# A change to a kernel

A Trainium2 kernel in raw Bass. Each change is traced through the code before it is run; then its result is given, and at the end why.

## The reference

~~~python
import numpy as np
import jax
import jax.numpy as jnp
def _softmax(x, axis=-1):
    return jax.nn.softmax(x, axis=axis)
def _gelu(x):
    return jax.nn.gelu(x, approximate=True)
def _silu(x):
    return jax.nn.silu(x)
def _sigmoid(x):
    return jax.nn.sigmoid(x)
def _layernorm(x, axis=-1, eps=1e-05):
    m = jnp.mean(x, axis=axis, keepdims=True)
    v = jnp.var(x, axis=axis, keepdims=True)
    return (x - m) / jnp.sqrt(v + eps)
def _scatter_add(tgt, idx, src, axis=0):
    return tgt.at[idx].add(src)
def _segment_sum(src, seg, n):
    return jax.ops.segment_sum(src, seg, n)
kernel_name = 'mk_cond_seq_d1_seqx_r4_0f0baf'
def setup_inputs(seed: int=0):
    np.random.seed(seed)
    _w = jnp.asarray
    def _rec_inputs():
        import jax
        import jax.numpy as jnp
        _rk = jax.random.key(seed)
        x = -0.0003482 + 1 * jax.random.normal(jax.random.fold_in(_rk, 1), (2, 1024, 288), jnp.float32)
        _lenS = 1024 - jax.random.randint(jax.random.fold_in(_rk, 7), (2,), 0, max(1, 1024 // 4) + 1, jnp.int32)
        _lenS2 = 1024 - jax.random.randint(jax.random.fold_in(_rk, 8), (2,), 0, max(1, 1024 // 4) + 1, jnp.int32)
        cond_1152 = -0.00342701 + 1.00097 * jax.random.normal(jax.random.fold_in(_rk, 11), (2, 288), jnp.float32)
        return (x, cond_1152)
    x, cond_1152 = _rec_inputs()
    def _L0_cond_setup():
        import jax, jax.numpy as jnp
        import numpy as np
        B, T, D, H = (64, 64, 288, 16)
        HD = D // H
        EPS = 1e-06
        def _ln(x):
            mu = jnp.mean(x, axis=-1, keepdims=True)
            var = jnp.var(x, axis=-1, keepdims=True)
            return (x - mu) * jax.lax.rsqrt(var + EPS)
        def _modulate(x, shift, scale):
            return x * (1.0 + scale[:, None, :]) + shift[:, None, :]
        def _attn(x, Wq, Wk, Wv, Wp, bp):
            b, t, d = x.shape
            q = (x @ Wq).reshape(b, t, H, HD).transpose(0, 2, 1, 3)
            k = (x @ Wk).reshape(b, t, H, HD).transpose(0, 2, 1, 3)
            v = (x @ Wv).reshape(b, t, H, HD).transpose(0, 2, 1, 3)
            scores = jnp.einsum('bhqd,bhkd->bhqk', q, k) / np.sqrt(HD)
            mask = jnp.triu(jnp.ones((t, t), bool), k=1)
            scores = jnp.where(mask, -jnp.inf, scores)
            w = jax.nn.softmax(scores, axis=-1)
            ctx = jnp.einsum('bhqk,bhkd->bhqd', w, v).transpose(0, 2, 1, 3).reshape(b, t, d)
            return ctx @ Wp + bp
        def _mlp(x, W1, b1, W2, b2):
            return jax.nn.silu(x @ W1 + b1) @ W2 + b2
        key = jax.random.key(seed)
        ks = jax.random.split(key, 12)
        s = lambda fan_in: 1.0 / np.sqrt(fan_in)
        return {'x': jax.random.normal(ks[0], (B, T, D), jnp.float32), 'c': jax.random.normal(ks[1], (B, D), jnp.float32), 'Wq': jax.random.normal(ks[2], (D, D), jnp.float32) * s(D), 'Wk': jax.random.normal(ks[3], (D, D), jnp.float32) * s(D), 'Wv': jax.random.normal(ks[4], (D, D), jnp.float32) * s(D), 'Wp': jax.random.normal(ks[5], (D, D), jnp.float32) * s(D), 'bp': jnp.zeros((D,), jnp.float32), 'W1': jax.random.normal(ks[6], (D, 4 * D), jnp.float32) * s(D), 'b1': jnp.zeros((4 * D,), jnp.float32), 'W2': jax.random.normal(ks[7], (4 * D, D), jnp.float32) * s(4 * D), 'b2': jnp.zeros((D,), jnp.float32), 'Wa': jax.random.normal(ks[8], (D, 6 * D), jnp.float32) * s(D), 'ba': jnp.zeros((6 * D,), jnp.float32)}
    _L0_cond_all = _L0_cond_setup()
    _L0_cond_in = {k: v for k, v in _L0_cond_all.items() if k in ('Wq', 'Wk', 'Wv', 'Wp', 'bp', 'W1', 'b1', 'W2', 'b2', 'Wa', 'ba')}
    del _L0_cond_all
    return {'x': x, 'cond_1152': cond_1152, 'L0_cond_Wq': _L0_cond_in['Wq'], 'L0_cond_Wk': _L0_cond_in['Wk'], 'L0_cond_Wv': _L0_cond_in['Wv'], 'L0_cond_Wp': _L0_cond_in['Wp'], 'L0_cond_bp': _L0_cond_in['bp'], 'L0_cond_W1': _L0_cond_in['W1'], 'L0_cond_b1': _L0_cond_in['b1'], 'L0_cond_W2': _L0_cond_in['W2'], 'L0_cond_b2': _L0_cond_in['b2'], 'L0_cond_Wa': _L0_cond_in['Wa'], 'L0_cond_ba': _L0_cond_in['ba']}
def reference(x, cond_1152, L0_cond_Wq, L0_cond_Wk, L0_cond_Wv, L0_cond_Wp, L0_cond_bp, L0_cond_W1, L0_cond_b1, L0_cond_W2, L0_cond_b2, L0_cond_Wa, L0_cond_ba):
    import jax
    import jax.numpy as jnp
    def _L0_cond_ref(x, c, Wq, Wk, Wv, Wp, bp, W1, b1, W2, b2, Wa, ba):
        import jax, jax.numpy as jnp
        import numpy as np
        B, T, D, H = (64, 64, 288, 16)
        HD = D // H
        EPS = 1e-06
        def _ln(x):
            mu = jnp.mean(x, axis=-1, keepdims=True)
            var = jnp.var(x, axis=-1, keepdims=True)
            return (x - mu) * jax.lax.rsqrt(var + EPS)
        def _modulate(x, shift, scale):
            return x * (1.0 + scale[:, None, :]) + shift[:, None, :]
        def _attn(x, Wq, Wk, Wv, Wp, bp):
            b, t, d = x.shape
            q = (x @ Wq).reshape(b, t, H, HD).transpose(0, 2, 1, 3)
            k = (x @ Wk).reshape(b, t, H, HD).transpose(0, 2, 1, 3)
            v = (x @ Wv).reshape(b, t, H, HD).transpose(0, 2, 1, 3)
            scores = jnp.einsum('bhqd,bhkd->bhqk', q, k) / np.sqrt(HD)
            mask = jnp.triu(jnp.ones((t, t), bool), k=1)
            scores = jnp.where(mask, -jnp.inf, scores)
            w = jax.nn.softmax(scores, axis=-1)
            ctx = jnp.einsum('bhqk,bhkd->bhqd', w, v).transpose(0, 2, 1, 3).reshape(b, t, d)
            return ctx @ Wp + bp
        def _mlp(x, W1, b1, W2, b2):
            return jax.nn.silu(x @ W1 + b1) @ W2 + b2
        mod = jax.nn.silu(c) @ Wa + ba
        sh_msa, sc_msa, g_msa, sh_mlp, sc_mlp, g_mlp = jnp.split(mod, 6, axis=1)
        x = x + g_msa[:, None, :] * _attn(_modulate(_ln(x), sh_msa, sc_msa), Wq, Wk, Wv, Wp, bp)
        x = x + g_mlp[:, None, :] * _mlp(_modulate(_ln(x), sh_mlp, sc_mlp), W1, b1, W2, b2)
        return x
    x = _L0_cond_ref(x, cond_1152, L0_cond_Wq, L0_cond_Wk, L0_cond_Wv, L0_cond_Wp, L0_cond_bp, L0_cond_W1, L0_cond_b1, L0_cond_W2, L0_cond_b2, L0_cond_Wa, L0_cond_ba)
    return x
_drawn_inputs = setup_inputs
def setup_inputs(seed=0):
    import zlib
    import numpy as np
    out = dict(_drawn_inputs(seed))
    spreads = {'L0_cond_bp': (0.0, 0.1),
     'L0_cond_b1': (0.0, 0.1),
     'L0_cond_b2': (0.0, 0.1),
     'L0_cond_ba': (0.0, 0.1)}
    factors = {}
    for name, (base, spread) in spreads.items():
        noise = np.random.default_rng([zlib.crc32(name.encode()), seed]).standard_normal(out[name].shape)
        drawn = base * np.exp(spread * noise) if base else spread * noise
        out[name] = jnp.asarray(drawn.astype(out[name].dtype))
    for name, factor in factors.items():
        out[name] = (out[name] * factor).astype(out[name].dtype)
    return out
~~~

## The kernel

This version passes the check below. Parts that the changes do not touch are left out, as marked.

~~~python
import numpy as np
import concourse.bass as bass
from concourse import mybir
def conditioned_transformer_block(nc, x, cond, Wq, Wk, Wv, Wp, bp, W1, b1, W2, b2, Wa, ba, out):
    f32, f32r, bf16, f16 = mybir.dt.float32, mybir.dt.float32r, mybir.dt.bfloat16, mybir.dt.float16
    ALU, ACT, AX = mybir.AluOpType, mybir.ActivationFunctionType, mybir.AxisListType
    B, L, D = x.shape
    P = nc.NUM_PARTITIONS
    H = 16
    HD = D // H
    F = W1.shape[1]
    EPS = 1e-6
    SCALE = 1.0 / float(np.sqrt(HD))
    NEG = -1e30
    TILES = B * L // P
    TQ = L // P
    CHUNK = 512
    CT = CHUNK // P
    FULL = D // P
    REM = D - FULL * P
    XC = D + 2 * REM
    RR = 3 * REM
    RB = RR + 2
    MF = F // P
# ... lines 25 to 28 left out
    HEADS = B * H
    SR = 3 * HD
    SM = SR + 2
    VP = HD + 1
    KC = 96
    NK = D // KC
    GROUPS = [[0], [1, 7], [2, 6], [3, 5], [4]]
    GW = [sum(L - P * kt for kt in g) for g in GROUPS]
    GOFF = [sum(GW[:g]) for g in range(len(GROUPS))]
    NG = len(GROUPS)
    PCOLS = sum(GW)
    KOFF = {}
    for g, kts in enumerate(GROUPS):
        at = GOFF[g]
        for kt in kts:
# ... lines 44 to 58 stand in the diff
        size = int(np.prod(shape[1:])) * (2 if dt in (bf16, f16) else 4)
        where = cursor[0] if at is None else at[0]
        t = nc.alloc_sbuf_tensor_at(name, shape, dt, offset=where)
        (cursor if at is None else at)[0] = where + (size + 31 & ~31)
        return t
# ... lines 64 to 66 left out
    gate = place("gate", [P, B, 2, D], f32)
# ... lines 68 to 78 left out
    ident = place("ident", [P, P], f32)
# ... lines 80 to 85 left out
    res = place("res", [P, 2, D], f32)
# ... lines 87 to 93 left out
    wa_sb = place("wa_sb", [P, NK, 6 * D], f32, a1)
    c_t = place("c_t", [P, NK, B], f32, a1)
    sc_t = place("sc_t", [P, NK, B], f32, a1)
    sc_b = place("sc_b", [P, NK, B, P], f32, a1)
    a2 = [area]
    q_st = place("q_st", [P, 2, L], f32r, a2)
    k_st = place("k_st", [P, 2, L], f32r, a2)
    mneg = place("mneg", [P, 3, P], f32, a2)
# ... lines 102 to 108 left out
    w1_h = place("w1_h", [P, FULL, F], f32r, a3)
    w1_r = place("w1_r", [P, F], f32r, a3)
    w2_r = place("w2_r", [P, D], f32r, a3)
# ... lines 112 to 116 left out
    w2_h = place("w2_h", [P, MF, D], f32r, a3)
    w2_l = place("w2_l", [P, MF, D], f32r, a3)
    v_at = max(a1[0], a2[0], a3[0])
# ... lines 120 to 125 stand in the diff
    raw2b = place("raw2b", [P, D], f32, ar)
    hs = place("hs", [P, 3, CHUNK], f32, ar)
    V_HEADS_1 = -(-3 * F * 4 // (TQ * 3 * VP * 2))
    V_HEADS_2 = -(-(3 * F + MF * D + D) * 4 // (TQ * 3 * VP * 2))
    assert V_HEADS_2 <= HEADS - 3
    assert max(av[0], ar[0]) <= nc.sbuf_usable_end, (av[0], ar[0], nc.sbuf_usable_end)
    from contextlib import ExitStack
    with ExitStack() as ctx:
        ps = ctx.enter_context(nc.psum_tensor("ps", [P, 8, 512], f32))
# ... lines 135 to 141 stand in the diff
            "pool_made", "consts_made", "silu_c", "cond_rows", "mod_mm", "mod_ready", "gate_mm", "gate_ready"))
        bias_split, mod2_mm = sem("bias_split"), sem("mod2_mm")
        wqkv_hi, wqkv_split, wp_hi, wp_split, w1_hi, w1_split, w2_hi, w2_split = (sem(n) for n in (
            "wqkv_hi", "wqkv_split", "wp_hi", "wp_split", "w1_hi", "w1_split", "w2_hi", "w2_split"))
        ln_step, std_ready, mod_copied, xn_ready, t_ready, y_ready, xh_ready, xl_ready, xt_used = (sem(n) for n in (
            "ln_step", "std_ready", "mod_copied", "xn_ready", "t_ready", "y_ready", "xh_ready", "xl_ready", "xt_used"))
        qk_ready, qk_hi, qk_evac, v_ready, v_hi, v_evac, v_mid, v_split = (sem(n) for n in (
# ... lines 149 to 152 left out
        ones_ready, max_ready, max_used, mt_ready, mt_hi, mt_used, st_ready, exp_done = (sem(n) for n in (
            "ones_ready", "max_ready", "max_used", "mt_ready", "mt_hi", "mt_used", "st_ready", "exp_done"))
        lo_vector, lo_pool, pv_ready, pv_used, rden_ready, ctx_ready = (sem(n) for n in (
# ... lines 156 to 165 left out
        slot2 = ps[:, 0:2, :].rearrange("p a c -> p (a c)")
        slot1 = ps[:, 2, :]
        st_slot = [ps[:, 3:5, :].rearrange("p a c -> p (a c)"), ps[:, 5:7, :].rearrange("p a c -> p (a c)")]
# ... lines 169 to 176 stand in the diff
            cols = slice(GOFF[g], GOFF[g] + GW[g])
            w = pt[r][:, cols]
# ... lines 179 to 183 left out
        def stack(tensor, r):
            return tensor[64 * (r % 2):64 * (r % 2) + SM, r // 2, :]
        def load_weight(eng, dst, src, signal):
            n = src.shape[1]
            eng.dma_start(dst[:, 0:FULL, 0:n], src[0:FULL * P, :].rearrange("(k p) n -> p k n", p=P)).then_inc(signal, 16)
            for i in range(3):
                eng.dma_start(dst[i * REM:(i + 1) * REM, FULL, 0:n], src[FULL * P:D, :]).then_inc(signal, 16)
        def load_bias(eng, dst, src, signal):
            for i in range(2):
# ... lines 193 to 201 stand in the diff
            for c in range(TQ // CT):
                load_tokens(c)
            for i, w in enumerate((Wq, Wk, Wv)):
                load_weight(sp, raw[:, :, i * D:(i + 1) * D], w, wqkv_in)
# ... lines 206 to 216 left out
            def load_stacks(n, r):
                q, k = stack(q_st, r).bitcast(f32), stack(k_st, r).bitcast(f32)
                for part, (qe, ke) in enumerate(((0, 0), (1, 0), (0, 1))):
                    to = slice(part * HD, (part + 1) * HD)
                    sp.dma_start(q[to, :], qk_dram[qe, 0, bass.ds(n * HD, HD), :]).then_inc(stacks_in[r], 16)
                    sp.dma_start(k[to, :], qk_dram[ke, 1, bass.ds(n * HD, HD), :]).then_inc(stacks_in[r], 16)
            def maximum_rows(n, r):
                sp.wait_ge(mt_used, n + 1)
                for e in range(2):
                    sp.dma_start(stack(q_st, r)[SR + e:SR + e + 1, :].bitcast(f32),
# ... lines 227 to 234 stand in the diff
                    maximum_rows(n - 1, (r - 1) % 3)
                if not isinstance(n, int) or 2 <= n and n + 1 < HEADS:
                    sp.wait_ge(st_ready, count(NG * (n - 1)))
                    load_stacks(n + 1, (r + 1) % 3)
# ... lines 239 to 259 left out
        def _(pool):
# ... lines 261 to 272 left out
            then_made(nc.gpsimd.affine_select(out=mask_t[:], in_=mask_t[:], compare_op=ALU.is_ge, fill=NEG,
# ... lines 274 to 279 stand in the diff
                for k in range(FULL):
# ... lines 281 to 285 left out
            def lo_of_transposed(cc, ci, par):
                for k in range(3):
                    pool.wait_ge(xh_ready, 3 * cc + k + 1)
                    if k < FULL:
                        nc.gpsimd.tensor_tensor(xl[:, par, k, :], y[:, par, k, :], xh[:, par, k, :].bitcast(f32),
                                                ALU.subtract).then_inc(xl_ready, 1)
                    else:
                        rows = slice(2 * REM, RR)
                        pool.wait_ge(xl_ready, 3 * ci + k + XL_CREDIT)
                        nc.gpsimd.tensor_tensor(xr[rows, par, :], y[rows, par, k, :], xr[rows, par, :].bitcast(f32),
                                                ALU.subtract).then_inc(xl_ready, 1)
                pool.wait_ge(xl_ready, 3 * (ci + 1) + XL_CREDIT)
# ... lines 298 to 300 left out
            def pool_first(j, last):
                for par in range(2):
# ... lines 303 to 313 stand in the diff
                pool_first(j, False)
            pool_first(B - 1, True)
            def pool_lo(n, r, g):
                pool.wait_ge(exp_done, NG * n + g + 1)
                lo_part(nc.gpsimd, n, r, g).then_inc(lo_pool, 1)
# ... lines 319 to 325 stand in the diff
                    pool.wait_ge(rden_ready, m + 1)
# ... lines 327 to 353 stand in the diff
                    for m in range(MF):
# ... lines 355 to 367 left out
        def _(act):
# ... lines 369 to 373 left out
            def round_weight(loaded, value, hi_done, dst_h, dst_r, src, n, rows):
                act.wait_ge(loaded, value)
                nc.scalar.activation(dst_h[:, :, :], src[:, 0:FULL, 0:n], ACT.Copy).then_inc(hi_done, 1)
                nc.scalar.activation(dst_r[0:rows, :], src[0:rows, FULL, 0:n], ACT.Copy).then_inc(hi_done, 1)
            def standard_deviation(g, j):
                act.wait_ge(ln_step, LN_STEPS * g + LN_STEPS - 1)
                rows = bass.ds(TQ * j, TQ)
                nc.scalar.activation(lnv[:, 4, rows], lnv[:, 3, rows], ACT.Sqrt).then_inc(std_ready, 1)
            def hi_of_transposed(cc, par, from_psum=False):
                act.wait_ge(xt_used, cc - 2 + 1 + XT_CREDIT)
                for k in range(3):
                    if from_psum:
                        act.wait_ge(t_ready, 3 * cc + k + 1)
                    else:
                        act.wait_ge(y_ready, 3 * cc + k + 1 + Y_CREDIT)
# ... lines 389 to 397 stand in the diff
                    c = 2 * j + par
                    for m, rows in enumerate(QKP):
# ... lines 400 to 416 stand in the diff
                m = n - 1
                act.wait_ge(pv_ready, count(m - 2))
                for g in range(NG):
                    act.wait_ge(st_ready, NG * m + g + 1)
# ... lines 421 to 428 left out
            def context_rows(j, par):
                for t in range(CT):
                    row = ctx_sb[:, CT * par + t, bass.ds(j, 1), :]
# ... lines 432 to 451 stand in the diff
                for par in range(2):
                    c = 2 * j + par
                    for m in range(MF):
                        act.wait_ge(w1_ready, MF * c + m + 1)
                        act.wait_ge(hl_ready, MF * c + m - 3 + 1 + HS_CREDIT)
                        nc.scalar.activation(hs[:, m % 3, :], ps[:, 3 + m % 3, :], ACT.Silu).then_inc(h_ready, 1)
# ... lines 458 to 465 left out
        def _(dve):
            for signal, credit in ((y_ready, Y_CREDIT), (xl_ready, XL_CREDIT), (xt_used, XT_CREDIT), (v_evac, V_CREDIT),
                                   (v_split, VS_CREDIT), (res1_ready, WP_CREDIT), (x2_ready, RES_CREDIT),
                                   (x3_ready, RES_CREDIT), (h_ready, H_CREDIT), (hl_ready, HS_CREDIT), (res2_ready, W2_CREDIT)):
                dve.sem_inc(signal, credit)
# ... lines 471 to 476 stand in the diff
            last.then_inc(v_split, 1)
            def tile_statistics(g, j, ready):
                for t in range(TQ):
                    ready(t)
                    nc.vector.bn_stats(stats[:, bass.ds(TQ * j + t, 1), :].rearrange("p a c -> p (a c)"),
                                       x_sb[:, bass.ds(TQ * j + t, 1), :].rearrange("p a c -> p (a c)")).then_inc(ln_step, 1)
# ... lines 483 to 496 left out
            def inverse_deviations(g, j):
                dve.wait_ge(std_ready, g + 1)
                rows = bass.ds(TQ * j, TQ)
                nc.vector.reciprocal(lnv[:, 5, rows], lnv[:, 4, rows]).then_inc(ln_step, 1)
                dve.wait_ge(ln_step, LN_STEPS * (g + 1))
            def normalized_rows(j, par):
                for t in range(CT):
                    tile = TQ * j + CT * par + t
                    mean, rstd = lnv[:, 0, bass.ds(tile, 1)], lnv[:, 5, bass.ds(tile, 1)]
                    nc.vector.tensor_scalar(xn[:, par, t:t + 1, 0:D], x_sb[:, bass.ds(tile, 1), :], mean, rstd,
                                            ALU.subtract, ALU.mult).then_inc(xn_ready, 1)
                    nc.vector.tensor_scalar(xn[:, par, t, D:XC].rearrange("p (e c) -> p e c", e=2),
                                            x_sb[:, bass.ds(tile, 1), FULL * P:D].to_broadcast([P, 2, REM]), mean, rstd,
                                            ALU.subtract, ALU.mult).then_inc(xn_ready, 1)
            def transposed(cc, ci, par, kind):
                for k in range(3):
                    rows = slice(0, P) if k < FULL else slice(0, RR)
                    dve.wait_ge(t_ready, 3 * cc + k + 1)
                    dve.wait_ge(xl_ready, 3 * (ci - 2) + k + 1 + XL_CREDIT)
                    nc.vector.tensor_scalar(y[rows, par, k, :], ps[rows, k, :], mod_now[rows, k, kind + 1:kind + 2],
                                            mod_now[rows, k, kind:kind + 1], ALU.mult, ALU.add).then_inc(y_ready, 1)
            def modulation_of(j, kind, value):
                for rows, ks in ((slice(0, P), slice(0, FULL)), (slice(0, RR), slice(FULL, 3))):
                    nc.vector.tensor_copy(mod_now[rows, ks, kind:kind + 2],
                                          modv[rows, bass.ds(j, 1), ks, kind:kind + 2].rearrange("p a k g -> p (a k) g")).then_inc(mod_copied, 1)
                dve.wait_ge(mod_copied, value)
            def bias_rows(hi_done, dst_r, src):
# ... lines 524 to 531 stand in the diff
                        nc.vector.tensor_scalar(modv[rows, b, ks, first + 1], mod_ps[rows, ks, first + 1, b], 1.0, None,
                                                ALU.add).then_inc(signal, 1)
# ... lines 534 to 537 left out
            for k in range(NK):
# ... lines 539 to 550 stand in the diff
                    c = 2 * j + par
                    if par == 0 and not last:
                        for tokens_in in x_in[TQ // CT:]:
# ... lines 554 to 556 left out
                    for m, rows in enumerate(QKP):
# ... lines 558 to 567 stand in the diff
                        dve.wait_ge(v_hi, CT * c + t + 1)
                        dve.wait_ge(v_split, CT * c + t - 2 + 1 + VS_CREDIT + 1)
                        nc.vector.tensor_tensor(v_res[:, t % 2, :].rearrange("p (h d) -> p h d", h=H),
                                                ps[:, 3 + t, 0:D].rearrange("p (h d) -> p h d", h=H), v_part(j, par, t)(0),
                                                ALU.subtract).then_inc(v_evac, 1)
# ... lines 573 to 576 left out
            dve_first(B - 1, True)
# ... lines 578 to 584 stand in the diff
                dve.wait_ge(mt_ready, n + 1)
                nc.vector.tensor_copy(m_t[0:TQ, r, 0, :], slot1[0:TQ, 0:P]).then_inc(mt_hi, 1)
# ... lines 587 to 589 left out
            def vector_lo(n, r, g):
                dve.wait_ge(exp_done, NG * n + g + 1)
# ... lines 592 to 599 left out
            def dve_head(n, r):
                fixed = isinstance(n, int)
                for s, i in enumerate(ORDER):
                    if s == 0 and (not fixed or 1 <= n <= HEADS):
                        split_maximum(n - 1, (r - 1) % 3)
                    if not fixed or n < HEADS:
                        dve.wait_ge(max_ready, TQ * n + s + 1)
                        src = (slot2 if s % 2 == 0 else slot1)[:, 0:(i + 1) * P]
                        nc.vector.tensor_reduce(mneg[:, r, i:i + 1], src, axis=AX.X, op=ALU.max, negate=True).then_inc(max_used, 1)
                    if s in LO_VECTOR_AT and (not fixed or 2 <= n <= HEADS + 1):
                        vector_lo(n - 2, (r - 2) % 3, LO_VECTOR_AT[s])
                    if s == SUMS_AT and (not fixed or 3 <= n <= HEADS + 2):
                        sums(n - 3, r)
# ... lines 613 to 623 stand in the diff
            def context_lo(cc, par):
                for k in range(3):
                    dve.wait_ge(xh_ready, 3 * cc + k + 1)
                    if k < FULL:
                        nc.vector.tensor_tensor(xl[:, par, k, :], ps[:, k, :], xh[:, par, k, :].bitcast(f32),
                                                ALU.subtract).then_inc(y_ready, 1)
                    else:
                        rows = slice(2 * REM, RR)
                        nc.vector.tensor_tensor(xr[rows, par, :], ps[rows, k, :], xr[rows, par, :].bitcast(f32),
# ... lines 633 to 666 stand in the diff
                    if par == 0 and not last:
                        tile_statistics(B + j + 1, j + 1, lambda t: dve.wait_ge(x2_ready, TQ * (j + 1) + t + 1 + RES_CREDIT))
# ... lines 669 to 689 left out
            dve_mlp(B - 1, True)
# ... lines 691 to 699 stand in the diff
                            for kk in range(NK):
                                rows = KC + 1 if kk == 0 else KC
                                last = mm(ps[p0:p0 + cols, bank, at:at + B],
                                          wa_sb[0:rows, kk, group * D + k * P:group * D + k * P + cols],
                                          sc_t[0:rows, kk, :], start=kk == 0, stop=kk == NK - 1)
                return last
            def gate_products(b, i):
# ... lines 707 to 719 stand in the diff
                    cols = slice(k * P, (k + 1) * P) if k < FULL else slice(FULL * P, XC)
                    rows = P if k < FULL else RR
                    pe.wait_ge(y_ready, 3 * (cc - 1) + k + 1 + Y_CREDIT)
                    for t in range(CT):
                        last = nc.tensor.transpose(ps[0:rows, k, t * P:(t + 1) * P], xn[:, par, t, cols], ident[:])
                    last.then_inc(t_ready, 1)
# ... lines 726 to 742 left out
            def pe_first(j, last):
                for par in range(2):
                    c = 2 * j + par
                    pe.wait_ge(xl_ready, 3 * (c + 1) + XL_CREDIT)
                    for m, rows in enumerate(QKP):
                        if m < CT:
                            pe.wait_ge(v_evac, CT * (c - 1) + m + 1 + V_CREDIT)
# ... lines 750 to 757 stand in the diff
                    pe.wait_ge(v_ready, CT * (c + 1))
                    pe.sem_inc(xt_used, 1)
            with pe.Fori(0, B - 1) as j:
                pe_first(j, False)
# ... lines 762 to 770 stand in the diff
                if fixed and n == WARM_AT:
                    warm = v_sb[:, 0, :, :].rearrange("p k c -> p (k c)")
                    for _ in range(8):
                        mm(ps[:, 7, 0:TQ * 3 * VP], ident_b[:], warm, start=True, stop=True)
# ... lines 775 to 780 stand in the diff
                        pe.wait_ge(max_used, count(TQ * n + s - 1))
                        if s == 1:
                            pe.wait_ge(mt_used, n)
                        slot = slot2 if s % 2 == 0 else slot1
                        for c0 in range(0, (i + 1) * P, CHUNK):
# ... lines 786 to 808 stand in the diff
                if g == 0:
                    pe.wait_ge(m_rows[r], 2 * 16 * (k3 + 1))
                pe.wait_ge(exp_done, count(NG * n + g - 1))
# ... lines 812 to 821 left out
            def weighted_values(n, r, i):
# ... lines 823 to 834 left out
                if i == TQ - 1:
                    last.then_inc(pv_ready, 1)
            for n in range(FIRST):
                pe_head(n, n % 3, n // 3, n)
            with pe.Fori(0, (HEADS - FIRST) // LOOPED) as j:
                for i in range(LOOPED):
# ... lines 841 to 850 stand in the diff
                    c = 2 * j + par
                    pe.wait_ge(y_ready, 3 * (2 * B + c + 1) + Y_CREDIT)
                    for t in range(CT):
                        pe.wait_ge(res1_ready, CT * (c - 1) + t + 1 + WP_CREDIT)
                        tokens_first(ps[:, 3 + t, 0:D], wp_h, wp_l, wp_r, slice(0, D), par, t, RB).then_inc(wp_ready, 1)
# ... lines 856 to 907 left out
~~~

## The check

Each version is built for the chip and then run in the instruction-level simulator with its race detector on. The run must end, and the outputs must be finite and agree with the reference within bounds. A version can fail by a data race, a semaphore race, a deadlock, NaN or inf, wrong values, a read of memory that it has not written, or a refusal by the build. The simulator fills memory that was never written with NaN and refuses most reads of bytes that still belong to an earlier tile.

## Change 1, to the kernel above

~~~diff
--- before.py
+++ after.py
@@ -44,15 +44,17 @@
             KOFF[kt] = at
             at += L - P * kt
     ORDER = [7, 3, 6, 2, 5, 1, 4, 0]
-    VALUES_AT = [[0, 1, 2, 3, 4], [5, 6], [7], [], [], [], [], []]
-    SCORES_T_AT = {2: 0, 3: 1, 4: 2, 5: 3, 6: 4}
-    LO_VECTOR_AT, SUMS_AT = {1: 1, 3: 4}, 4
-    WARM_AT = 3
+    VALUES_AT = [[2, 3, 4], [5], [6, 7], [], [], [], [], []]
+    EARLY_VALUES = [0, 1]
+    SCORES_T_AT = [[], [], [0], [1], [2], [3], [4], []]
+    LO_VECTOR_AT, SUMS_AT = {1: 1}, 4
+    WARM_AT = 2
+    NEXT_AT = 2
     LN_STEPS = TQ + 8
     LOOPED = 6
     FIRST = HEADS % LOOPED + LOOPED
     GROUP_OF = {kt: g for g, kts in enumerate(GROUPS) for kt in kts}
-    VECTOR_LOS, POOL_LOS = [1, 4], [0, 2, 3]
+    VECTOR_LOS, POOL_LOS = [1], [0, 2, 3, 4]
     qk_dram = nc.dram_tensor("qk_scratch", [2, 2, B * D, L], f32).ap()
     cursor = [nc.sbuf_base + 63 & ~63]
     def place(name, shape, dt, at=None):
@@ -120,6 +122,7 @@
     av = [v_at]
     v_sb = place("v_sb", [P, HEADS, TQ, 3 * VP], bf16, av)
     v_res = place("v_res", [P, 2, D], f32, av)
+    ones = place("ones", [P, P], f32r, av)
     ar = [v_at]
     raw1 = place("raw1", [P, 3, F], f32, ar)
     raw2 = place("raw2", [P, MF, D], f32, ar)
@@ -135,7 +138,7 @@
         def sem(name):
             return ctx.enter_context(nc.semaphore(name))
         x_in = [sem(f"x_in{c}") for c in range(B * L // CHUNK)]
-        wa_rest_in = sem("wa_rest_in")
+        wa_rest_in, ones_in, mod2_ready = sem("wa_rest_in"), sem("ones_in"), sem("mod2_ready")
         cond_in, wa_in, wqkv_in, wp_in, w1_in, w2_in = (sem(n) for n in (
             "cond_in", "wa_in", "wqkv_in", "wp_in", "w1_in", "w2_in"))
         pool_made, consts_made, silu_c, cond_rows, mod_mm, mod_ready, gate_mm, gate_ready = (sem(n) for n in (
@@ -169,8 +172,8 @@
         pv = ps[:, 7, 0:TQ * 3 * VP].rearrange("p (i c) -> p i c", i=TQ)
         Y_CREDIT, XL_CREDIT, XT_CREDIT, V_CREDIT, VS_CREDIT = 3, 6, 2, CT, 2
         WP_CREDIT, RES_CREDIT, H_CREDIT, HS_CREDIT, W2_CREDIT = CT, 2, 3, 3, 2
-        MOD_BANK = 7
-        mod_ps = ps[:, MOD_BANK, 0:12 * B].rearrange("p (k g b) -> p k g b", k=3, g=4)
+        MOD_BANK, MOD2_BANK = 7, 3
+        GATE_BANKS = [0, 1, 2, 7]
         def v_part(j, par, t):
             return lambda i: v_sb[:, bass.ds(H * j, H), CT * par + t, i * VP:i * VP + HD]
         def lo_part(engine, n, r, g):
@@ -193,9 +196,6 @@
                 eng.dma_start(dst[i:i + 1, :], src.rearrange("(a n) -> a n", a=1)).then_inc(signal, 16)
         @block.sync
         def _(sp):
-            for k in range(NK):
-                with nc.allow_non_contiguous_dma(reason="the conditioning vector, a few hundred numbers"):
-                    sp.dma_start(c_t[0:KC, k, :], cond[:, k * KC:(k + 1) * KC].rearrange("b p -> p b")).then_inc(cond_in, 16)
             def load_tokens(c):
                 sp.dma_start(x_sb[:, c * CT:(c + 1) * CT, :],
                              x_tok[c * CHUNK:(c + 1) * CHUNK, :].rearrange("(t p) d -> p t d", p=P)).then_inc(x_in[c], 16)
@@ -227,8 +227,12 @@
                                  m_t[0:TQ, r, e, :].bitcast(f32)).then_inc(m_rows[r], 16)
             for m in range(5):
                 sp.wait_ge(qk_out[m], 16 * len(QK_RUNS[m]) * (B * L // CHUNK))
+            sp.wait_ge(v_ready, TILES)
+            load_stacks(0, 0)
             sp.wait_ge(ones_ready, 1)
-            load_stacks(0, 0)
+            for r in range(3):
+                sp.dma_start(stack(k_st, r)[SR:SM, :].bitcast(f32).rearrange("e (i c) -> e i c", i=TQ),
+                             ones[0:2, :].bitcast(f32).unsqueeze(1).to_broadcast([2, TQ, P])).then_inc(ones_in, 16)
             load_stacks(1, 1)
             def sp_head(n, r):
                 if not isinstance(n, int) or 1 <= n <= HEADS:
@@ -274,6 +278,9 @@
                                               base=0, pattern=[[1, P]], channel_multiplier=-1))
             pool.wait_ge(pool_made, 6)
             nc.gpsimd.tensor_copy(ident_b[:], ident[:]).then_inc(consts_made, 1)
+            for k in range(NK):
+                with nc.allow_non_contiguous_dma(reason="the conditioning vector, a few hundred numbers"):
+                    pool.dma_start(c_t[0:KC, k, :], cond[:, k * KC:(k + 1) * KC].rearrange("b p -> p b")).then_inc(cond_in, 16)
             pool.dma_start(wa_sb[0:KC, :, 2 * D:], Wa[:, 2 * D:].rearrange("(k p) n -> p k n", p=KC)).then_inc(wa_rest_in, 16)
             def split_weight(hi_done, split, dst_h, dst_l, dst_r, src, n):
                 pool.wait_ge(hi_done, 2)
@@ -303,11 +310,8 @@
                     if par == 0 or not last:
                         lo_of_transposed(2 * j + par + 1, 2 * j + par + 1, 1 - par)
                     for t in range(CT):
-                        n = CT * (2 * j + par) + t
                         dst = v_part(j, par, t)
-                        pool.wait_ge(v_evac, n + 1 + V_CREDIT)
-                        nc.gpsimd.tensor_copy(dst(1), v_res[:, t % 2, :].rearrange("p (h d) -> p h d", h=H)).then_inc(v_mid, 1)
-                        pool.wait_ge(v_mid, n + 1)
+                        pool.wait_ge(v_mid, CT * (2 * j + par) + t + 1)
                         nc.gpsimd.tensor_tensor(dst(2), v_res[:, t % 2, :].rearrange("p (h d) -> p h d", h=H), dst(1),
                                                 ALU.subtract).then_inc(v_split, 1)
             with pool.Fori(0, B - 1) as j:
@@ -319,7 +323,9 @@
             def pool_head(n, r):
                 if not isinstance(n, int) or 2 <= n <= HEADS + 1:
                     pool_lo(n - 2, (r - 2) % 3, 3)
-                if not isinstance(n, int) or 1 <= n <= HEADS:
+                if not isinstance(n, int) or 2 <= n <= HEADS + 1:
+                    pool_lo(n - 2, (r - 2) % 3, 4)
+                if not isinstance(n, int) or 1 <= n <= HEADS + 0:
                     pool_lo(n - 1, (r - 1) % 3, 0)
                 if not isinstance(n, int) or 3 <= n <= HEADS + 2:
                     m = n - 3
@@ -327,27 +333,28 @@
                     nc.gpsimd.tensor_tensor(
                         ctx_sb[:, :, :, :].rearrange("p i b d -> p i (b d)")[:, :, bass.ds(m * HD, HD)],
                         csum[:, r, :, 0:HD], rden[:, r, :].unsqueeze(2).to_broadcast([P, TQ, HD]), ALU.mult).then_inc(ctx_ready, 1)
-                if not isinstance(n, int) or 1 <= n <= HEADS:
+                if not isinstance(n, int) or 1 <= n <= HEADS + 0:
                     pool_lo(n - 1, (r - 1) % 3, 2)
             for n in range(FIRST):
                 pool_head(n, n % 3)
             with pool.Fori(0, (HEADS - FIRST) // LOOPED) as j:
                 for i in range(LOOPED):
                     pool_head(LOOPED * j + FIRST + i, (FIRST + i) % 3)
-            for n in range(HEADS, HEADS + 3):
+            for n in range(HEADS, HEADS + 2):
                 pool_head(n, n % 3)
             pool.wait_ge(w1_hi, 2)
             pool.wait_ge(pv_ready, HEADS - 1)
             for k in range(FULL):
                 nc.gpsimd.tensor_tensor(w1_l[:, k, :], raw1[:, k, :], w1_h[:, k, :].bitcast(f32), ALU.subtract).then_inc(w1_split, 1)
+            pool_head(HEADS + 2, (HEADS + 2) % 3)
             with pool.Fori(0, B) as j:
                 for t in range(TQ):
                     pool.wait_ge(res1_ready, TQ * j + t + 1 + WP_CREDIT)
                     xt = x_sb[:, bass.ds(TQ * j + t, 1), :]
                     nc.gpsimd.tensor_tensor(xt, xt, res[:, t % 2:t % 2 + 1, :], ALU.add).then_inc(x2_ready, 1)
+            lo_of_transposed(8, 4, 0)
             pool.wait_ge(w2_hi, 1)
             nc.gpsimd.tensor_tensor(w2_l[:, :, :], raw2[:, :, :], w2_h[:, :, :].bitcast(f32), ALU.subtract).then_inc(w2_split, 1)
-            lo_of_transposed(8, 4, 0)
             def pool_mlp(j, last):
                 for par in range(2):
                     c = 2 * j + par
@@ -389,9 +396,9 @@
                     rows = slice(0, P) if k < FULL else slice(0, RR)
                     src = ps[rows, k, :] if from_psum else y[rows, par, k, :]
                     nc.scalar.activation(xh[:, par, k, :] if k < FULL else xr[rows, par, :], src, ACT.Copy).then_inc(xh_ready, 1)
+            standard_deviation(0, 0)
             round_weight(wqkv_in, 12 * 16, wqkv_hi, wqkv_h, wqkv_r, raw, 3 * D, RR)
             round_weight(wp_in, 6 * 16, wp_hi, wp_h, wp_r, wp_stage, D, RB)
-            standard_deviation(0, 0)
             hi_of_transposed(0, 0)
             def act_first(j, last):
                 for par in range(2):
@@ -400,17 +407,26 @@
                         act.wait_ge(qk_out[m], 16 * len(QK_RUNS[m]) * c)
                         act.wait_ge(qk_ready, 5 * c + m + 1)
                         nc.scalar.activation(qk_st[0:rows, m, 0, :], ps[0:rows, 3 + m, :], ACT.Copy).then_inc(qk_hi, 1)
-                    if par == 0 and not last:
-                        standard_deviation(j + 1, j + 1)
-                    if par == 0 or not last:
-                        hi_of_transposed(c + 1, 1 - par)
-                    for t in range(CT):
-                        act.wait_ge(v_ready, CT * c + t + 1)
-                        nc.scalar.activation(v_part(j, par, t)(0), ps[:, 3 + t, 0:D].rearrange("p (h d) -> p h d", h=H),
-                                             ACT.Copy).then_inc(v_hi, 1)
+                        if m == NEXT_AT and par == 0 and not last:
+                            standard_deviation(j + 1, j + 1)
+                        if m == NEXT_AT and (par == 0 or not last):
+                            hi_of_transposed(c + 1, 1 - par)
+                    for t in range(CT + 1):
+                        if t < CT:
+                            act.wait_ge(v_ready, CT * c + t + 1)
+                            nc.scalar.activation(v_part(j, par, t)(0), ps[:, 3 + t, 0:D].rearrange("p (h d) -> p h d", h=H),
+                                                 ACT.Copy).then_inc(v_hi, 1)
+                        if t > 0:
+                            act.wait_ge(v_evac, CT * c + t + V_CREDIT)
+                            nc.scalar.activation(v_part(j, par, t - 1)(1), v_res[:, (t - 1) % 2, :].rearrange("p (h d) -> p h d", h=H),
+                                                 ACT.Copy).then_inc(v_mid, 1)
             with act.Fori(0, B - 1) as j:
                 act_first(j, False)
             act_first(B - 1, True)
+            for b in range(B):
+                for i in range(2):
+                    act.wait_ge(gate_mm, 2 * b + i + 1)
+                    nc.scalar.activation(gate[:, b, i, :], ps[:, GATE_BANKS[2 * b + i], 0:D], ACT.Copy).then_inc(gate_ready, 1)
             def act_head(n, r, i):
                 if isinstance(n, int) and not 1 <= n <= HEADS:
                     return
@@ -432,20 +448,21 @@
                     nc.scalar.activation(xn[:, par, t:t + 1, 0:D], row, ACT.Copy).then_inc(xn_ready, 1)
                     nc.scalar.activation(xn[:, par, t, D:XC].rearrange("p (e c) -> p e c", e=2),
                                          row[:, :, FULL * P:D].to_broadcast([P, 2, REM]), ACT.Copy).then_inc(xn_ready, 1)
+            act.wait_ge(st_ready, NG * HEADS)
+            round_weight(w1_in, 6 * 16, w1_hi, w1_h, w1_r, raw1, F, RB)
             act.wait_ge(pv_ready, HEADS - 2)
-            act.wait_ge(st_ready, NG * HEADS)
             for j in range(B):
                 act.wait_ge(ctx_ready, H * (j + 1))
                 act.wait_ge(t_ready, 3 * 2 * (B + j))
                 for par in range(2):
                     context_rows(j, par)
-                if j == 0:
-                    round_weight(w1_in, 6 * 16, w1_hi, w1_h, w1_r, raw1, F, RB)
+                if j == B - 1:
+                    act.wait_ge(w2_in, 3 * 16)
+                    act.wait_ge(pv_ready, HEADS)
+                    nc.scalar.activation(w2_h[:, :, :], raw2[:, :, :], ACT.Copy).then_inc(w2_hi, 1)
+                    nc.scalar.activation(w2_r[RR:RB, :], raw2b[RR:RB, :], ACT.Copy).then_inc(w2_hi, 1)
                 for par in range(2):
                     hi_of_transposed(2 * B + 2 * j + par, par, from_psum=True)
-            act.wait_ge(w2_in, 3 * 16)
-            nc.scalar.activation(w2_h[:, :, :], raw2[:, :, :], ACT.Copy).then_inc(w2_hi, 1)
-            nc.scalar.activation(w2_r[RR:RB, :], raw2b[RR:RB, :], ACT.Copy).then_inc(w2_hi, 1)
             standard_deviation(B, 0)
             hi_of_transposed(4 * B, 0)
             def act_mlp(j, last):
@@ -471,6 +488,7 @@
             nc.vector.memset(sc_t[:], 1.0).then_inc(cond_rows, 1)
             nc.vector.memset(minus1[:].bitcast(f32), -1.0)
             nc.vector.memset(xr[RR:RB, :, :].bitcast(f32), -1.0).then_inc(cond_rows, 1)
+            nc.vector.memset(ones[:].bitcast(f32), 1.0).then_inc(ones_ready, 1)
             nc.vector.memset(v_sb[:, :, :, HD:HD + 1], 1.0)
             for i in (1, 2):
                 last = nc.vector.memset(v_sb[:, :, :, i * VP + HD:(i + 1) * VP], 0.0)
@@ -524,8 +542,9 @@
                 dve.wait_ge(hi_done, 2)
                 nc.vector.scalar_tensor_tensor(dst_r[RR:RB, :], dst_r[RR:RB, :].bitcast(f32), ident[RR:RB, RR + 1:RR + 2],
                                                src[RR:RB, ...], ALU.mult, ALU.subtract).then_inc(bias_split, 1)
-            def modulations(first, ready, signal):
+            def modulations(first, bank, ready, signal):
                 dve.wait_ge(ready, 1)
+                mod_ps = ps[:, bank, 0:12 * B].rearrange("p (k g b) -> p k g b", k=3, g=4)
                 for b in range(B):
                     for rows, ks in ((slice(0, P), slice(0, FULL)), (slice(0, RR), slice(FULL, 3))):
                         nc.vector.tensor_copy(modv[rows, b, ks, first], mod_ps[rows, ks, first, b]).then_inc(signal, 1)
@@ -539,12 +558,12 @@
                 rows = KC + 1 if k == 0 else KC
                 nc.vector.tensor_copy(sc_b[0:rows, k, :, :], sc_t[0:rows, k, :].unsqueeze(2).to_broadcast([rows, B, P])).then_inc(silu_c, 1)
             inverse_deviations(0, 0)
-            for par in range(2):
-                normalized_rows(0, par)
-            modulations(0, mod_mm, mod_ready)
+            normalized_rows(0, 0)
+            modulations(0, MOD_BANK, mod_mm, mod_ready)
             dve.wait_ge(mod_ready, 4 * B)
             modulation_of(0, 0, 2)
             transposed(0, 0, 0, 0)
+            normalized_rows(0, 1)
             bias_rows(wp_hi, wp_r, wp_stage[:, FULL, :])
             def dve_first(j, last):
                 for par in range(2):
@@ -558,10 +577,10 @@
                         dve.wait_ge(qk_hi, 5 * c + m + 1)
                         nc.vector.tensor_tensor(qk_st[0:rows, m, 1, :], ps[0:rows, 3 + m, :], qk_st[0:rows, m, 0, :].bitcast(f32),
                                                 ALU.subtract).then_inc(qk_evac, 1)
-                    if par == 1 and not last:
-                        modulation_of(j + 1, 0, 2 * (j + 2))
-                    if par == 0 or not last:
-                        transposed(c + 1, c + 1, 1 - par, 0)
+                        if m == NEXT_AT and par == 1 and not last:
+                            modulation_of(j + 1, 0, 2 * (j + 2))
+                        if m == NEXT_AT and (par == 0 or not last):
+                            transposed(c + 1, c + 1, 1 - par, 0)
                     if par == 0 and not last:
                         inverse_deviations(j + 1, j + 1)
                     for t in range(CT):
@@ -578,7 +597,6 @@
             dve.wait_ge(v_ready, TILES)
             dve.wait_ge(wp_split, FULL + 1)
             dve.wait_ge(bias_split, 1)
-            nc.vector.memset(k_st[:].bitcast(f32), 1.0).then_inc(ones_ready, 1)
             nc.vector.memset(mneg[:], 0.0).then_inc(ones_ready, 1)
             dve.wait_ge(ones_ready, 2)
             def split_maximum(n, r):
@@ -613,11 +631,7 @@
             for n in range(FIRST):
                 dve_head(n, n % 3)
                 if n == 0:
-                    dve.wait_ge(gate_mm, 1)
-                    for b in range(B):
-                        for i in range(2):
-                            nc.vector.tensor_copy(gate[:, b, i, :], ps[:, 3 + 2 * b + i, 0:D]).then_inc(gate_ready, 1)
-                    modulations(2, mod2_mm, gate_ready)
+                    modulations(2, MOD2_BANK, mod2_mm, mod2_ready)
             with dve.Fori(0, (HEADS - FIRST) // LOOPED) as j:
                 for i in range(LOOPED):
                     dve_head(LOOPED * j + FIRST + i, (FIRST + i) % 3)
@@ -633,34 +647,36 @@
                                                 ALU.subtract).then_inc(y_ready, 1)
             for n in range(HEADS, HEADS + 2):
                 dve_head(n, n % 3)
-            for par in range(2):
-                context_lo(2 * B + par, par)
-            dve_head(HEADS + 2, (HEADS + 2) % 3)
             dve.wait_ge(w1_hi, 2)
             nc.vector.tensor_tensor(w1_r[REM:2 * REM, :], raw1[REM:2 * REM, FULL, :], w1_r[REM:2 * REM, :].bitcast(f32),
                                     ALU.subtract).then_inc(w1_split, 1)
             bias_rows(w1_hi, w1_r, raw1[:, FULL, :])
-            def gated_context(j):
-                for t in range(TQ):
-                    n = TQ * j + t
+            dve_head(HEADS + 2, (HEADS + 2) % 3)
+            for par in range(2):
+                context_lo(2 * B + par, par)
+            def gated_context(j, par):
+                for t in range(CT):
+                    n = TQ * j + CT * par + t
                     dve.wait_ge(wp_ready, n + 1)
                     dve.wait_ge(x2_ready, n - 2 + 1 + RES_CREDIT)
-                    nc.vector.tensor_tensor(res[:, t % 2:t % 2 + 1, :], ps[:, 3 + t % CT:4 + t % CT, 0:D],
+                    nc.vector.tensor_tensor(res[:, t % 2:t % 2 + 1, :], ps[:, 3 + t:4 + t, 0:D],
                                             gate[:, bass.ds(j, 1), 0, :], ALU.mult).then_inc(res1_ready, 1)
             with dve.Fori(0, B - 1) as j:
-                gated_context(j)
+                for par in range(2):
+                    gated_context(j, par)
                 for par in range(2):
                     context_lo(2 * B + 2 * (j + 1) + par, par)
             tile_statistics(B, 0, lambda t: dve.wait_ge(x2_ready, t + 1 + RES_CREDIT))
-            gated_context(B - 1)
             variances(B, 0)
+            gated_context(B - 1, 0)
+            inverse_deviations(B, 0)
+            modulation_of(0, 2, 2 * B + 2)
+            normalized_rows(0, 0)
+            gated_context(B - 1, 1)
+            transposed(4 * B, 2 * B, 0, 2)
+            normalized_rows(0, 1)
             dve.wait_ge(w2_hi, 2)
             bias_rows(w2_hi, w2_r, raw2b)
-            inverse_deviations(B, 0)
-            modulation_of(0, 2, 2 * B + 2)
-            for par in range(2):
-                normalized_rows(0, par)
-            transposed(4 * B, 2 * B, 0, 2)
             def dve_mlp(j, last):
                 for par in range(2):
                     c = 2 * j + par
@@ -691,9 +707,9 @@
         @block.tensor
         def _(pe):
             mm = nc.tensor.matmul
-            def modulation_products(first, bank):
-                for k in range(3):
-                    for g in (first, first + 1):
+            def modulation_products(ks, gs, bank):
+                for k in ks:
+                    for g in gs:
                         group = (0, 1, 3, 4)[g]
                         at = (k * 4 + g) * B
                         for p0, cols in ([(0, P)] if k < FULL else [(i * REM, REM) for i in range(3)]):
@@ -707,13 +723,13 @@
                 for kk in range(NK):
                     rows = KC + 1 if kk == 0 else KC
                     group = (2, 5)[i]
-                    last = mm(ps[:, 3 + 2 * b + i, 0:D], sc_b[0:rows, kk, b, :], wa_sb[0:rows, kk, group * D:(group + 1) * D],
+                    last = mm(ps[:, GATE_BANKS[2 * b + i], 0:D], sc_b[0:rows, kk, b, :], wa_sb[0:rows, kk, group * D:(group + 1) * D],
                               start=kk == 0, stop=kk == NK - 1)
                 return last
             pe.wait_ge(wa_in, 32)
             pe.wait_ge(silu_c, 1)
             pe.wait_ge(cond_rows, 2)
-            modulation_products(0, MOD_BANK).then_inc(mod_mm, 1)
+            modulation_products(range(3), (0, 1), MOD_BANK).then_inc(mod_mm, 1)
             def transposes(cc, par):
                 pe.wait_ge(xn_ready, 2 * CT * (cc + 1))
                 for k in range(3):
@@ -750,8 +766,8 @@
                         else:
                             pe.wait_ge(qk_evac, 5 * c)
                         weights_first(ps[:, 3 + m, :], wqkv_h, wqkv_l, wqkv_r, slice(m * P, (m + 1) * P), par, RR).then_inc(qk_ready, 1)
-                    if par == 0 or not last:
-                        transposes(c + 1, 1 - par)
+                        if m == NEXT_AT and (par == 0 or not last):
+                            transposes(c + 1, 1 - par)
                     for t in range(CT):
                         pe.wait_ge(qk_evac, 5 * c + t + 1)
                         tokens_first(ps[:, 3 + t, 0:D], wqkv_h, wqkv_l, wqkv_r, slice(2 * D, 3 * D), par, t, RR).then_inc(v_ready, 1)
@@ -762,9 +778,12 @@
             pe_first(B - 1, True)
             pe.wait_ge(y_ready, 3 * 2 * B + Y_CREDIT)
             pe.wait_ge(qk_evac, 5 * 2 * B)
-            pe.wait_ge(v_evac, TILES + V_CREDIT)
             pe.wait_ge(wa_rest_in, 16)
             pe.wait_ge(silu_c, 1 + NK)
+            for b in range(B):
+                for i in range(2):
+                    gate_products(b, i).then_inc(gate_mm, 1)
+            pe.wait_ge(gate_ready, 2 * B)
             def pe_head(n, r, k3, place_of):
                 fixed = isinstance(n, int)
                 q, k = stack(q_st, r), stack(k_st, r)
@@ -775,6 +794,9 @@
                 scores, maxima = not fixed or n < HEADS, not fixed or 1 <= n <= HEADS
                 values = not fixed or 3 <= n <= HEADS + 2
                 for s, i in enumerate(ORDER):
+                    if s == 0 and maxima:
+                        pe.wait_ge(max_used, TQ * n)
+                        nc.tensor.transpose(slot1[:, 0:P], mneg[:, (r - 1) % 3, :], ident[:]).then_inc(mt_ready, 1)
                     if scores:
                         if s == 0:
                             pe.wait_ge(stacks_in[r], 6 * 16 * (k3 + 1))
@@ -786,23 +808,24 @@
                             c1 = min(c0 + CHUNK, (i + 1) * P)
                             mm(slot[:, c0:c1], q[0:SR, i * P:(i + 1) * P], k[0:SR, c0:c1], start=True, stop=c1 < (i + 1) * P)
                         mm(slot[:, i * P:(i + 1) * P], ident_b[:], mask[:], start=False, stop=True).then_inc(max_ready, 1)
-                    if s == 0 and maxima:
-                        pe.wait_ge(max_used, TQ * n)
-                        nc.tensor.transpose(slot1[:, 0:P], mneg[:, (r - 1) % 3, :], ident[:]).then_inc(mt_ready, 1)
-                    if fixed and n == 0 and s < 2 * B:
-                        last = gate_products(s // 2, s % 2)
-                        if s == 2 * B - 1:
-                            last.then_inc(gate_mm, 1)
-                    if fixed and n == 0 and s == TQ - 1:
-                        modulation_products(2, MOD_BANK).then_inc(mod2_mm, 1)
+                    if fixed and n == 0 and s == 0:
+                        pe.wait_ge(v_evac, TILES + V_CREDIT)
+                    if fixed and n == 0 and s < 6:
+                        last = modulation_products((s // 2,), (2 + s % 2,), MOD2_BANK)
+                        if s == 5:
+                            last.then_inc(mod2_mm, 1)
                     if fixed and n == 1 and s == 0:
-                        pe.wait_ge(gate_ready, 2 * B + 4 * B)
+                        pe.wait_ge(mod2_ready, 4 * B)
+                        pe.wait_ge(ones_in, 3 * 16)
                         pe.wait_ge(v_split, TILES + 1 + VS_CREDIT)
                     if values:
                         for tile in VALUES_AT[s]:
                             weighted_values(n - 3, r, tile)
-                    if maxima and s in SCORES_T_AT:
-                        transposed_scores(n - 1, (r - 1) % 3, k3 if r else k3 - 1, SCORES_T_AT[s], place_of - 1)
+                    if s == TQ - 1 and (not fixed or 2 <= n <= HEADS + 1):
+                        for tile in EARLY_VALUES:
+                            weighted_values(n - 2, (r - 2) % 3, tile)
+                    for g in SCORES_T_AT[s] if maxima else ():
+                        transposed_scores(n - 1, (r - 1) % 3, k3 if r else k3 - 1, g, place_of - 1)
             def transposed_scores(n, r, k3, g, place_of):
                 q, k = stack(q_st, r), stack(k_st, r)
                 slot = slot_of(place_of, g)
@@ -841,10 +864,10 @@
                     pe_head(LOOPED * j + FIRST + i, (FIRST + i) % 3, LOOPED // 3 * j + (FIRST + i) // 3, FIRST + i)
             for n in range(HEADS, HEADS + 2):
                 pe_head(n, n % 3, n // 3, n)
+            pe_head(HEADS + 2, (HEADS + 2) % 3, (HEADS + 2) // 3, HEADS + 2)
             pe.wait_ge(mt_used, HEADS)
             for par in range(2):
                 transposes(2 * B + par, par)
-            pe_head(HEADS + 2, (HEADS + 2) % 3, (HEADS + 2) // 3, HEADS + 2)
             pe.wait_ge(exp_done, NG * HEADS)
             def projection(j):
                 for par in range(2):
~~~

### Trace

1. The hunks, in order.
 - Schedules: VALUES_AT is redistributed, EARLY_VALUES = [0, 1] is new, SCORES_T_AT becomes a list, NEXT_AT = 2 is new, WARM_AT goes 3 to 2, and group 4's low part moves from vector to pool.
 - `ones` [P, P] f32r goes in region av. New semaphores are ones_in and mod2_ready. MOD2_BANK = 3 and GATE_BANKS = [0, 1, 2, 7].
 - sync: the c_t loads move to pool, stack 0 loads after v_ready, and three DMAs write ones into k_st rows SR:SM.
 - pool: the v mid copy moves to act, a lo of group 4 is added, and head HEADS+2 and lo_of_transposed(8, 4, 0) move.
 - act: NEXT_AT placement, the v mid copy, gate copies from PSUM, and w1 and w2 rounding moved.
 - vector: a memset of ones, the k_st memset removed, the gate copies removed, and the epilogue reordered.
 - tensor: gates before the heads, modulation products inside head 0, the maximum transpose ahead of the scores, and early values.

2. Space. `ones` adds 128*4 = 512 bytes to av. With HEADS = 32, TQ = 8, VP = 19, v_sb holds 32*8*57*2 = 29184 bytes. ar holds raw1 at 3*1152*4 = 13824, raw2 at 9*288*4 = 10368, raw2b at 1152 and hs at 6144, which is 31488. av was 29184 + 2304 = 31488 and is now 32000. The maximum grows by 512 bytes; the base cannot be formed. Growth is small.

3. Does `ones` overlap live data? It sits at v_at+31488, past hs, which ends at v_at+31488. Regions a1, a2 and a3 end at or below v_at. So the bytes are unshared, and vector writes them before the sync DMA, which waits `ones_ready >= 1`.

4. ones_ready counting. The memset of `ones` gives 1 and the mneg memset gives the second; vector's `wait_ge(ones_ready, 2)` covers both on one queue. Sync needs only the first. mneg lies in a2. q_st is 2*1024*4 = 8192 bytes, k_st another 8192, and mneg starts at area+16384. wa_sb is 3*1728*4 = 20736 bytes. So q_st, k_st and mneg all overlap wa_sb.

5. Who still reads wa_sb? The gate products read groups 2 and 5, columns 576:864 and 1440:1728, and modulation_products(…, (2, 3), MOD2_BANK) reads groups 3 and 4 during head 0. In the old version these too ran in head 0, after load_stacks(0, 0). Byte map of wa_sb: row kk starts at kk*6912, and groups 3 and 4 cover columns 864:1440, bytes 3456:5760 within each row. Thus kk=0 covers 3456:5760, kk=1 10368:12672 and kk=2 17280:19584.

6. Stacks against those bytes. Stack r stands at `[64*(r%2) : +SM, r//2]`: r=0 is partitions 0:56 and bytes 0:4096 of q_st, r=1 is partitions 64:120 of the same, r=2 is partitions 0:56 and bytes 4096:8192. load_stacks(0, 0) would write q bytes 0:4096 while Wa kk=0 bytes 3456:4096 on partitions 0:56 are read later. That would destroy weights, unless `area` is laid out differently. Is a1 also starting at area? The line giving a1 (left out, within 87 to 93) does not print; a2 is `[area]` and `v_at = max(a1[0], a2[0], a3[0])` suggests a common base but proves nothing about its offset. In the passing code head 0's gate products and group 3 and 4 products ran after stack 0 loaded, and the old memset of k_st (all partitions, bytes 8192:16384 of a2) ran before pe_head(0).

7. Question: would that memset have overwritten wa_sb if the bases were equal? wa_sb kk=1 spans 6912:13824, so the gate group 2 columns at 9216:10368 would have been ones before the gate products. The earlier version passes, so wa_sb cannot lie over k_st. The unseen lines must place wa_sb off q_st, k_st and mneg, or the arena is larger than these numbers suggest. The conflict of step 6 therefore closes by the old memset.

8. k_st ones rows. The old memset wrote all rows; now rows SR:SM = 54:56 of each stack come from ones_in and rows 0:54 from load_stacks. Scores read `q[0:SR]` and `k[0:SR]`, 54 rows. The transposed scores read up to SM. The first is in head 1, which waits `ones_in >= 48` at s == 0, before SCORES_T_AT[2]. Three DMAs at 16 give 48. Shape: destination [2, 8, 128], source [2, 128] unsqueezed to [2, 1, 128] and broadcast to [2, 8, 128]; a source may repeat. The fourth slot is never used as r < 3.

9. Does anything earlier own k_st's bytes? sync waits v_ready = TILES before load_stacks(0, 0) and the ones DMAs; the old vector memset waited v_ready and also wp_split, FULL + 1, and bias_split, 1. Those two waits protected phase-one staging from being overwritten: wp_stage feeds `split_weight` on pool and `bias_rows(wp_hi, wp_r, wp_stage[:, FULL, :])`. Sync's ones_ready wait no longer follows wp_split. Yet pool issues the wp split ahead of pool_first's lo_of_transposed calls, whose xl_ready the tensor engine needs for `xl_ready, 3*(c+1)` before v products. Vector's bias_rows for wp stands before dve_first. So v_ready = TILES follows both by data flow if the split is in that pool order; the pool lines 281 to 313 are partly left out, and the happens-before link passes through in-order queues. Completion is then what matters: later pool and vector instructions signalling. Both are FIFO engines, with waits such as `wait_ge(xl_ready, …)` on later ones.

10. Are q_st and k_st over qk_st or v_res readers? qk_out waits for all qk stores stay in sync before the loads. v_ready means that the last token products completed, so xh, wqkv readers on tensor are finished.

11. c_t loads on pool. `c_t` gets cond_in 3*16 as before, after consts_made; nothing on pool ahead of these loads waits for act, so no cycle appears.

12. v mid copy. Act at t > 0 waits `v_evac >= CT*c + t + V_CREDIT`, which is tile t-1 complete. v_evac of tile t-1 needs v_hi for t-1, already issued. Vector's evac of t needs v_split up to tile t-2, which needs v_mid t-2, issued by act at loop t-1. No cycle. `nc.scalar` writing v_sb against pool reading dst(1): v_mid. v_res reuse is by v_split, after both readers. Good.

13. NEXT_AT inside m = 2. Tensor issues m=0..2, then transposes(c+1) into banks 0:3, needing xn_ready = 8*(c+2). For c=0 that is vector's normalized_rows(0, 1), ahead of dve_first. For par=1, vector issues normalized_rows for j+1 in lines left out (573 to 576), with inverse_deviations(j+1) after m-loop of par 0. Standard deviation on act at m=2 of par 0 needs variances from vector, issued at par == 0 start. Vector's transposed at m=2 needs t_ready, which needs act's qk_hi of m=0 only for m=3 upwards. Act's hi waits y_ready, emitted by vector after qk_evac of m=2, whose qk_hi act already issued. No cycle. xl_ready of ci-2 is complete.
 Pool waits xh_ready, then the v parts, order unchanged.

14. Gates. GATE_BANKS 0, 1, 2, 7. Tensor waits y_ready 3*2B, so banks 0:3 were read. y_ready counting: transposes of the last tile 3 is y_ready 12. Bank 7: qk m=4 evacuated, and MOD_BANK read before. Act copies each after gate_mm and tensor waits gate_ready = 4. The dropped v_evac wait returns in head 0, s == 0, before MOD2_BANK 3. Is anything in head 0 before that using banks 3 to 6? Scores use slot2 and slot1, banks 0 to 2. The first s = 0 uses 0:2. Fine.
 MOD2 products start groups in one bank with different columns, each group completed before the next; head 1 waits mod2_ready = 4*B = 8: per b, two row sets, copy and scalar, 8 increments for B = 2. Matches.

15. Maximum transpose before scores. At head n it waits max_used TQ*n, which covers all of head n-1; slot1's last reader is s=7 of n-1. Scores s=1 wait `mt_used, n`. s=0 writes slot2, still guarded by max_used. Vector: split_maximum at s=0 precedes the max of s=0, so order agrees.

16. Early values. weighted_values(n-2) tiles 0, 1 at the end of head n, then tiles 2..7 at head n+1. Bank 7 `pv` is read by sums(n-3) on vector at SUMS_AT=4 of head n; tile 0 at end of head n needs pv_used for head n-3. The wait sits inside weighted_values (lines 823 to 834 left out). Sums(n-3) waits pv_ready, given by tile 7 at s=2, and vector reaches s=4 after max_ready s=4, so tensor does not block on itself. Lo readiness: tiles 0 and 1 of head n-2 need groups 0, 1 (kt 0, 1; group 1 by vector at s=1, group 0 by pool one head back). Fine.
 At HEADS+1 the early call serves head 31, finished in pe_head(HEADS+2).

17. Epilogue. Act now waits st_ready, NG*HEADS, then rounds w1 into w1_h over a3, with raw1 over v_sb heads below V_HEADS_1: ceil(13824/912)=16. Does w1_h overlap q_st, m_t, exp buffers still used by values of the last heads? w1_h is 2*1152*4 = 9216 bytes, w1_r 4608, w2_r 1152: to 14976 from a3's base, inside q_st and k_st (16384), whose last reader is the transposed scores, covered by st_ready. w1_l, on pool, waits pv_ready HEADS-1, kept. w2_h still waits for pv_ready HEADS. Pool's w1_l before pool_head(HEADS+2): pv_ready 31 comes from head HEADS+1, whose lo's are already issued. Vector waits w1_hi before sums of the last head; act's rounding waits for st_ready and w1_in. No cycle.
 Act's w2_hi inside j=B-1 waits pv_ready = HEADS, and tensor runs head HEADS+2 before transposes. Ctx_ready for j=1 needs pool_head(HEADS+2), present. Act's t_ready for j=1 is 3*2*(B+1), from `transposes(2 * B + par, par)` ahead of the projection. Pool x2 for tiles needs res1. lo_of_transposed(8, 4, 0) needs xh_ready from hi(8), after act; w2_split later, needed by MLP only. Vector's gated_context(B-1, 0) before inverse_deviations: std_ready independent. Closed.

18. Weighing. Riskiest new access: the ones DMA and load_stacks(0, 0) into a2 bytes without wp_split and bias_split waits; step 9 closes it by the FIFO queues in front of v_ready. Left-out lines hold the rest. No certain fault was found; a race on reused bytes remains the main doubt. The forecast is a pass.

Verdict before the run: it passes the check (chance of passing: 66 in 100).

### Result

The version passed the check.

## Why change 1 passed

A near version gave wrong values:

~~~text
output 0 (2, 1024, 288): relative error 6.184e-02 (under 2e-2 is asked for); farthest at (0, 114, 282): 2.4655957221984863 for 0.620413064956665
~~~

From that version to this one:

~~~diff
--- before.py
+++ after.py
@@ -49,5 +49,5 @@
     SCORES_T_AT = [[], [], [0], [1], [2], [3], [4], []]
     LO_VECTOR_AT, SUMS_AT = {1: 1}, 4
-    WARM_AT = 3
+    WARM_AT = 2
     NEXT_AT = 2
     LN_STEPS = TQ + 8
~~~

The fragile place is PSUM bank 7. The warm-up writes `ps[:, 7, 0:TQ * 3 * VP]`, which is 8\*57 = 456 columns and all of `pv`.

The change adds `EARLY_VALUES = [0, 1]`: at `s == TQ - 1` of head step n, tiles 0 and 1 of head n-2 go into `pv`. The first such call is at step 2, for head 0. Tiles 2 to 7 follow at step 3, and `sums(n - 3, r)` reads them there.

`WARM_AT = 2` puts the warm-up at the start of step 2, before that first write. With `WARM_AT = 3` it falls between the early tiles and `sums`, and overwrites columns 0:114 of head 0. Tensor instructions keep program order and `pv` is read only later, so this gives no race, only wrong numbers. The message fits: row 114 of batch 0 lies in tile 0, among the 256 rows hit. No run shows the per-row extent.

In the earlier kernel `WARM_AT = 3` was safe because `VALUES_AT` first wrote head 0's tiles inside step 3, after the warm-up.

At step 2 the other hazards close too. `pe.wait_ge(gate_ready, 2 * B)` covers the gate left in bank 7, and step 1's `pe.wait_ge(v_split, TILES + 1 + VS_CREDIT)` covers the warm-up's read of `v_sb`. The rule comes from the code's order.

On a chip. No chip run of this version is shown, and a pass in the simulator leaves that open.

The trace in hindsight. The forecast was right, but the trace never tested the place that mattered. Step 1 lists "WARM_AT goes 3 to 2"; step 16 checks early values against `sums` and the lows, never against the warm-up's write to bank 7. Step 18 names the ones DMA as the riskiest access instead.

Step 4 is false: "So q_st, k_st and mneg all overlap wa_sb" assumes a place for `wa_sb` that is not printed. Step 7 rightly withdraws it, since the old `k_st` memset would have destroyed group 2 of `wa_sb` before the gate products.

Step 13 is wrong in one clause, that the tensor engine needs act's `qk_hi` of m=0 for m=3 upwards: the printed waits there are `v_evac` of the chunk before for `m < CT` and `pe.wait_ge(qk_evac, 5 * c)` for m=4, which also counts only earlier chunks. Its finding of no cycle does not depend on that clause. Step 17 measures `w1_h`, `w1_r` and `w2_r` as lying inside `q_st` and `k_st`, which assumes a base for `a3` and nothing placed before them, and those lines are not printed. Its "w2_h still waits for pv_ready HEADS" is also off, since the diff adds that wait to act.

Step 9 rests on left-out pool lines, step 13 on left-out vector lines and step 16 on the unseen `pv_used` wait. The pass settles these in the simulator only.

To carry over. When a schedule change moves the first write of an accumulator to an earlier step, list every other writer of that bank on the same engine, dummy warm-up matmuls included, and check that none falls between the first write and the read. Between matmuls of one row tile, program order hides such an overwrite from a race detector.
